# A change to a kernel

A Trainium2 kernel in raw Bass. Each change is traced through the code before it is run; then its result is given, and at the end why.

## The inputs

From the reference program:

~~~python
kernel_name = 'mk_adj_resnorm_d4_adj_r2_1a0648'
~~~

The reference program's inputs, by name, type and shape:

~~~text
x: float32 [3327, 64]
adj: float32 [3327, 3327]
L0_gnn_weights: float32 [4, 64, 64]
L0_gnn_bias: float32 [64]
L1_gnn_t: float32 [1]
L1_gnn_B: float32 [64, 64]
L1_gnn_W1: float32 [65, 128]
L1_gnn_b1: float32 [128]
L1_gnn_W2: float32 [128, 64]
L1_gnn_b2: float32 [64]
L2_gnn_weight: float32 [64, 64]
L2_gnn_bias: float32 [64]
L3_gnn_weight: float32 [64, 64]
L3_gnn_bias: float32 [64]
~~~

## The kernel

This version passes the check below. Parts that the changes do not touch are left out, as marked.

~~~python
import itertools
import struct
from contextlib import ExitStack
import concourse.bass as bass
from concourse import mybir
F32 = mybir.dt.float32
BF16 = mybir.dt.bfloat16
U16 = mybir.dt.uint16
I32 = mybir.dt.int32
U8 = mybir.dt.uint8
ALU = mybir.AluOpType
ACT = mybir.ActivationFunctionType
AX_X = mybir.AxisListType.X
P = 128
N = 3327
D = 64
NB = (N + P - 1) // P
NP = NB * P
HB = NB // 2
EPS = 1e-5
CHUNKS = [(10, 3), (3, 4), (7, 3), (0, 3)]
NC = len(CHUNKS)
PAIRS = NB // 2
CUM = [sum(n for _, n in CHUNKS[:c + 1]) for c in range(NC)]
# ... lines 25 to 30 left out
assert sum(c for _, c in CHUNKS) == HB and NB % 2 == 0
# ... lines 32 to 38 left out
CODES = NB + 1
FIRST_CODES = 14
LATE_STAGES, STAGES = 3, 6
WEIGHT_RING = 6
JOB_ORDER = [6, 7, 0, 1, 2, 3, 4, 5]
PAIRS_IN = {8: 5, 9: 7, 10: 7, 11: 7, 12: 6, 13: 8, 14: 6, 15: 5, 16: 5, 17: 7, 18: 5, 19: 5, 20: 5, 21: 7, 22: 6, 23: 5, 24: 4, 25: 2, 26: 2}
# ... lines 45 to 47 left out
QUARTER = HB * P // 4
HALF_BANKS = [(0, 2, 4, 5), (1, 3, 6, 7)]
NEAR = 0.5
ROOT = 1.39459825
# ... lines 52 to 58 left out
COLS = {}
# ... lines 60 to 66 left out
SLOT = NB * P
# ... lines 68 to 71 left out
ON_VECTOR = (2, 5, 8, 11)
NF = D + 3
KA, KB = 2 * D, D + 16
# ... lines 75 to 84 stand in the diff
BODY = FULL6 * STEP6
XW_GROUPS = [(0, 7), (7, 7), (14, 6), (20, 6)]
def pair_starts(cnt):
    return [0, cnt - 2]
def bf16_parts(v):
    parts = []
    for _ in range(3):
# ... lines 92 to 96 left out
ROOT_PARTS = bf16_parts(struct.unpack("<f", struct.pack("<f", ROOT))[0])
def gnn_kernel(nc, a_blocks, xt, x_nat, wx, early, consts, few, late, tri, out):
    with ExitStack() as ctx:
        def sb(name, shape, dt=F32):
            return ctx.enter_context(nc.sbuf_tensor(name, shape, dt))
        def sem(name):
            return ctx.enter_context(nc.semaphore(name))
        slots = sb("slots", [P, HB * SLOT])
        REGION = NB * D
# ... lines 106 to 108 left out
        tri_sb = sb("tri_sb", [P, 2, P], BF16)
        wide_base = sb("wide_base", [P, 4 * P], U8)
        late_base = sb("late_base", [P, 3 * P], U8)
        codes = nc.dram_tensor("codes", (JOBS, P, CODES * 4 * P), U8, kind="Internal").ap()
        stats = sb("stats", [P, HB, 6])
        small = sb("small", [P, 8, NB])
        cols = sb("cols", [P, 12])
        neg_rs = sb("neg_rs", [P, NB])
        flag_i = sb("flag_i", [1, 1], I32)
        banks = ctx.enter_context(nc.psum_tensor("banks", [P, 8, 512], F32))
        hbias = cols[:, 9:10]
        base_bias = cols[:, 2:3]
        def const(name, rows=P):
            a, b = COLS[name]
            return cst[0:rows, a:b]
        ident = const("ident")
# ... lines 125 to 129 left out
        def words(a, n):
            return work[:, a:a + n]
# ... lines 132 to 135 left out
        def rows(n, h, s0, cnt):
# ... lines 137 to 139 left out
        X0, T1, X2 = -1, 1, 3
# ... lines 141 to 143 left out
        at = 3 * REGION + 3 * D
# ... lines 145 to 151 left out
        own, late_codes = 3 * REGION, REGION + 896
        spl_at = {11: own, 7: own + 192, 4: 768, 0: 1056, 24: own + 576, 17: own + 864, 20: own + 1152, 13: late_codes}
        assert 9 * D == 576 and SPL_W == 96 and 1152 + 4 * SPL_W <= REGION and 1056 + 4 * SPL_W <= REGION
        def split_of(j, cnt=1):
            first = max(b for b in spl_at if b <= j)
            return words(spl_at[first] + (j - first) * SPL_W, cnt * SPL_W).bitcast(BF16).rearrange("p (j c) -> p j c", c=3 * D)
        def steps_between(m):
            done = [range(k * HB + s0, k * HB + s0 + cnt) for k in range(2) for s0, cnt in CHUNKS][:m + 1]
# ... lines 160 to 166 left out
        stage = [words(own + 576 + 256 * n, 256).bitcast(U8) for n in range(LATE_STAGES)] + \
# ... lines 168 to 171 left out
        def stage_of(pair):
            return pair % STAGES if pair < LATE_PAIRS else (pair - LATE_PAIRS) % LATE_STAGES
        def stored_from(n, pairs):
            return 16 * sum(stage_of(pair) == n for pair in range(pairs))
        assert 896 + 768 <= REGION
        def base_of(job):
            c = job % NC
            if job < NC:
# ... lines 180 to 193 stand in the diff
        nf = words(0, NB * D).rearrange("p (b c) -> p b c", c=D)
        at = NB * (D + 1)
        v3 = words(at, REGION).rearrange("p (b c) -> p b c", c=D)
        at += REGION
        ot = words(at, 512)
        agg = words(at + 512, 4 * D).rearrange("p (b c) -> p b c", c=D)
        agg_flat = words(at + 512, 4 * D)
        tmp6 = words(at + 768, 4 * D).rearrange("p (b c) -> p b c", c=D)
        aggt = words(at + 1024, 2 * P)
        parts = words(at + 1280, NB * 6).bitcast(BF16).rearrange("p (b c) -> p b c", c=12)
        assert 1280 + NB * 6 <= 1440 and at + 1952 <= (X2 + 1) * REGION
        x3 = blocks(X2)
        stats6 = words(at + 1440, NB * 6).rearrange("p (b c) -> p b c", c=6)
        SQUARES_AT = at + 1952
        at = (X2 + 1) * REGION - NLATE
        assert SQUARES_AT + FINALS[0][1] * D <= at
        late_sb, lw3, lb3 = words(at, NLATE), words(at, 2 * D), words(at + 2 * D, D)
        t8 = SLOTS6 * SLOT
        ua, ub, va, vb = (slots[0:k, t8 + n * SLOT // 2:t8 + (n + 1) * SLOT // 2].bitcast(BF16)
                          for n, k in enumerate((KA, KB, KA, KB)))
# ... lines 214 to 222 stand in the diff
        sq = [pair_at(t8 + 4 * SLOT + 1024 * n) for n in range(2)]
        assert 1024 * S_PAIRS <= 2 * SLOT
        gen = [slots[:, t8 + 512 * n:t8 + 512 * (n + 1)] for n in range(12)]
        gen_s = gen[11]
        ut, vt, vt2 = (slots[0:NF, t8 + (2 + n) * SLOT:t8 + (3 + n) * SLOT] for n in range(3))
        gu = words(NB * (D + 1), NB * NF).rearrange("p (b c) -> p b c", c=NF)
# ... lines 229 to 243 left out
        prod = sem("chunk_product_done")
        y_rdy = sem("product_in_sbuf")
        bk = sem("product_turned_back")
        freed = sem("chunk_read")
        link = sem("vector_chain")
        ln_c = sem("norm_chain")
        ve = sem("variance_ready")
        rt = sem("root_ready")
        t4, c4, h4, a4, y4 = (sem(f"comm_{n}") for n in ("turned", "turned_in_sbuf", "hidden", "tanh", "read"))
# ... lines 253 to 263 left out
        el = [sem(f"codes_loaded_{part}") for part in ("early", "late")]
        fa = sem("decoded_by_act")
        fv = sem("decoded_by_vector")
        w_used = sem("weights_used")
        c5 = sem("decay_sum_in_sbuf")
        o5 = sem("decay_out")
        y5 = sem("decay_out_read")
        pm_t = sem("deviation_ready")
        pm_r = sem("deviation_turned")
        fl_i = sem("flag_ready")
# ... lines 274 to 280 stand in the diff
        mul_v = sem("times_a_vector")
        mul_p = sem("times_a_pool")
        s_used = sem("s_pairs_used")
        g_done = sem("general_forms_done")
        t_rdy = sem("general_weights_before_a")
# ... lines 286 to 300 left out
        def pairs_of(n):
            first = sum(count for at, count in PAIRS_IN.items() if at < n)
            return list(range(first, first + PAIRS_IN.get(n, 0)))
        def ring_free(eng, u):
            v = u - WEIGHT_RING
            if v < 0:
                if u == WEIGHT_RING - 1:
                    eng.wait_ge(prod, 7 * NC + 3)
# ... lines 309 to 312 left out
        def _(sp):
# ... lines 314 to 332 left out
            for c in range(NC):
                sp.wait_ge(prod, 2 * NC + c + 1)
# ... lines 335 to 341 left out
            for c in range(NC):
                sp.wait_ge(prod, 4 * NC + c + 1)
# ... lines 344 to 350 left out
            for c in range(NC):
                sp.wait_ge(prod, 6 * NC + c + 1)
# ... lines 353 to 355 left out
            def load_codes(half, e):
                first, n = e * FIRST_CODES, code_n[e]
                for c in range(NC):
                    w = CHUNKS[c][1] * P
                    src = codes[NC * (1 - half) + c][:, first * w:(first + n) * w]
                    if c == WIDE:
                        sp.dma_start(code_wide[e], src.rearrange("p (t w) -> p t w", w=w)).then_inc(el[e], 16)
                    else:
                        sp.dma_start(code_narrow[e][:, NARROW.index(c), :, :], src.rearrange("p (t w) -> p t w", w=w)).then_inc(el[e], 16)
            sp.wait_ge(prod, 7 * NC + 1)
            for n in range(STAGES):
# ... lines 367 to 377 stand in the diff
                sp.wait_ge(fa, CODES if e else FIRST_CODES)
                sp.wait_ge(fv, 2 * (CODES if e else FIRST_CODES))
                load_codes(1, e)
                if e == 0:
                    load_rows(3, 0)
            sp.wait_ge(y5, 4)
            sp.dma_start(late_sb, late).then_inc(l_ld, 16)
            wide = slots[:, 0:SLOTS6 * SLOT].rearrange("p (t w) -> p t w", t=2)
            with sp.Fori(2, FULL6) as t:
                sp.wait_ge(a_used, t - 1)
                src = a_blocks[0:FULL6 * STEP6].rearrange("(t b) q p w -> t p (b q) w", b=STEP6)
                sp.dma_start(wide[:, t % 2].rearrange("p (b w) -> p b w", b=STEP6 * RUNS), src[t]).then_inc(ld6, 16)
# ... lines 390 to 392 left out
            first = 0 if FULL6 % 2 == 0 else STEP6
# ... lines 394 to 413 left out
        def over_chunks(eng, body):
            body(0, 0, STEP6, True, STEP6)
            with eng.Fori(0, FULL6 // 2 - 1) as pair:
                body(pair * 2 + 1, 1, STEP6, False, STEP6)
# ... lines 418 to 425 stand in the diff
        def step6(q):
            t, h = divmod(q, PAIRS)
            return t, h, STEP6 if t < FULL6 else REST6
        def form_pair(q, w):
            b = 2 + 2 * (q % FORM_PAIRS)
            return banks[:, b:b + 2, 0:w]
# ... lines 432 to 437 left out
        def _(pool):
            with pool.Fori(0, 5) as g:
                for s in SLOT_ORDER:
                    pool.wait_ge(ld[s], 16 * g + 16)
                    pool.sem_inc(arrived, 1)
# ... lines 443 to 448 stand in the diff
                for q in range(TOTAL6):
                    t, h, cnt = step6(q)
# ... lines 451 to 465 left out
        def _(pe):
            pe.wait_ge(x_ld, 32)
            pe.wait_ge(w_r, 1)
            for n, (b0, cnt) in enumerate(XW_GROUPS):
                for b in range(b0, b0 + cnt):
                    last = pe.matmul(banks[:, 4 + n, (b - b0) * D:(b - b0 + 1) * D], xt_sb[:, b * P:(b + 1) * P], w0,
                                     start=True, stop=True)
                last.then_inc(xw_ps, 1)
            def product(n, c, chunk, all_arrived, operand, order, ready, between):
                s0, cnt = chunk
                pe.wait_ge(arrived, all_arrived)
                pe.wait_ge(y_rdy, n + 1)
                for h in range(PAIRS):
                    if h in between:
                        between[h]()
                    for side in range(2):
# ... lines 482 to 484 left out
                        last = pe.matmul(banks[side * D:(side + 1) * D, c % 2, 0:cnt * P], operand[:, order[at], :],
                                         a_slot[:, s0:s0 + cnt, order[at], :], start=(h == 0), stop=(h == PAIRS - 1))
                last.then_inc(prod, 1)
            def back(n, c, turn):
# ... lines 489 to 491 left out
                for i in range(CHUNKS[c][1]):
                    last = pe.matmul(banks[:, 2 + c % 2, i * w:(i + 1) * w], yt[c % 2][:, i * P:(i + 1) * P],
# ... lines 494 to 559 left out
            def sum4(m, c):
# ... lines 561 to 563 left out
                for i in range(CHUNKS[c][1]):
                    o = banks[:, 6 + c % 2, i * (D + 1):(i + 1) * (D + 1)]
                    pe.matmul(o, yt[c % 2][:, i * P:(i + 1) * P], const("btp"), start=True, stop=False)
                    last = pe.matmul(o[:, 0:D], ht[:, i * P:(i + 1) * P], const("w2"), start=False, stop=True)
# ... lines 568 to 579 left out
            def neighbours(half, t):
                if not half and t in splits_at:
                    pe.wait_ge(spl_rdy, splits_at[t])
                if t == 0:
                    pe.wait_ge(y_rdy, 8 * NC + 1 + half)
                    pe.wait_ge(y4, 2 * NC + 1 + half)
                    pe.wait_ge(c4, 2 * NC + 1)
                    pe.wait_ge(a4, 2 * NC + 1)
                u = half * CODES + t
                pe.wait_ge(fa, u + 1)
                pe.wait_ge(fv, 2 * u + 2)
# ... lines 591 to 593 left out
            def low_parts(half, steps):
                for n, bank in enumerate(HALF_BANKS[half]):
                    for t in steps:
                        side = t % 2
                        last = pe.matmul(banks[side * D:(side + 1) * D, bank, 0:QUARTER], split_of(NB - t)[:, 0, 2 * D:3 * D],
                                         wt[(half * CODES + t) % WEIGHT_RING][:, n * QUARTER:(n + 1) * QUARTER],
                                         start=False, stop=(t >= CODES - 2))
                last.then_inc(w_used, 1)
            def out5(half):
                pe.wait_ge(c5, 4 * (half + 1))
                for n, (b0, cnt) in enumerate(OUT5):
                    for b in range(b0, b0 + cnt):
# ... lines 606 to 612 stand in the diff
                    for step in steps:
                        neighbours(half, step)
# ... lines 615 to 626 stand in the diff
                side = jb % 2
                return pe.matmul(banks[side * D:(side + 1) * D, bank, 0:cnt * P], nf[:, jb, :], s[:, 0:cnt * P],
                                 start=(jb < 2), stop=(jb >= NB - 2))
            def back6(t, cnt, bank):
                pe.wait_ge(e6, t + 3)
                for i in range(cnt):
                    at = i * (D + 1)
                    last = pe.matmul(banks[:, bank, at:at + D + 1], ot[:, i * P:(i + 1) * P], const("unfold"),
                                     start=True, stop=True)
                last.then_inc(b6, 1)
            def turn6(t, cnt, bank):
                pe.wait_ge(z6, t + 1)
                for i in range(cnt // 2):
                    last = pe.transpose(banks[:, bank, i * P:(i + 1) * P], agg_flat[:, i * P:(i + 1) * P], ident)
                last.then_inc(t6, 1)
            def out6(t, cnt, bank):
                pe.wait_ge(c6, t + 1)
                for i in range(cnt // 2):
                    last = pe.matmul(banks[:, bank, i * P:(i + 1) * P], aggt[:, i * P:(i + 1) * P], lw3,
                                     start=True, stop=True)
                last.then_inc(o6, 1)
# ... lines 648 to 651 left out
            def forms(q):
                t, h, cnt = step6(q)
                w = cnt * P
                before = q - FORM_PAIRS
                if before >= 0:
                    if before % PAIRS in ON_VECTOR:
                        pe.wait_ge(mul_v, times_by_vector(before + 1))
                    else:
                        pe.wait_ge(s_rdy, before + 1)
                for u in range(2):
                    jb, o = 2 * h + u, form_pair(q, w)[:, u]
                    pe.matmul(o, ua[:, jb * P:(jb + 1) * P], chunk_of(va, t, w), start=True, stop=False)
                    last = pe.matmul(o, ub[:, jb * P:(jb + 1) * P], chunk_of(vb, t, w), start=False, stop=True)
                last.then_inc(f_done, 1)
            def near(q):
# ... lines 667 to 680 left out
                else:
                    pe.wait_ge(mul_p, times_by_pool(q + 1))
                for u in range(2):
# ... lines 684 to 700 stand in the diff
                for stage in (back6, turn6, out6):
                    stage(FULL6, REST6, FULL6 % 2)
            with pe.Else():
                turned = 0
                for rnd in range(3):
                    pe.wait_ge(nat, rnd + 1)
                    for b0 in range(0, NB, 4):
                        pe.wait_ge(ft_c, turned + 1)
                        for b in range(b0, min(b0 + 4, NB)):
                            last = pe.transpose(banks[0:NF, 4 + turned % RING, (b - b0) * P:(b - b0 + 1) * P],
                                                gu[:, b, :], ident)
                        last.then_inc(ft_t, 1)
                        turned += 1
                pe.wait_ge(ft_c, RING + turned)
                def general(t, par, cnt, first, nxt):
                    for jb in range(NB):
                        pe.wait_ge(t_rdy, t * NB + (jb + RING))
                        for b, v in ((4, vt), (5, vt2)):
                            ins = pe.matmul(banks[:, b, 0:cnt * P], ut[:, jb * P:(jb + 1) * P], chunk_of(v, t, cnt * P),
                                            start=True, stop=True)
                        ins.then_inc(g_done, 1)
# ... lines 722 to 728 left out
                        pe.wait_ge(t_rdy, t * NB + (jb + RING + 1))
# ... lines 730 to 736 left out
        def _(act):
# ... lines 738 to 745 left out
            def root(nb, b0=0):
                act.activation(small[:, 3, b0:b0 + nb], small[:, 2, b0:b0 + nb], ACT.Sqrt).then_inc(rt, 1)
# ... lines 748 to 750 left out
            def store_codes(n, part):
                for pair in pairs_of(n)[part]:
# ... lines 753 to 755 left out
                    act.wait_ge(v_rdy, 2 * pair + 2)
                    to = stage_of(pair)
                    if stored_from(to, pair):
                        act.wait_ge(st_done[to], stored_from(to, pair))
                    act.activation(stage[to][:, 0:2 * w], counts[pair % 3][:, 0:2 * w], ACT.Relu,
                                   bias=cols[:, 3:4], scale=-1.0).then_inc(cv, 1)
                    act.wait_ge(cv, pair + 1)
                    act.dma_start(codes[job][:, (2 * i + 1) * w:(2 * i + 3) * w], stage[to][:, 0:2 * w])\
                        .then_inc(st_done[to], 16)
            for n in range(6 * NC):
                c = n % NC
                if n > 4 * NC:
                    act.wait_ge(ve, n - 4 * NC)
# ... lines 769 to 774 left out
            def turned4(m, c):
                act.wait_ge(t4, m + 1)
                act.copy(xt2, banks[:, 4, 0:2 * P].rearrange("p (q i) -> p q i", i=P)).then_inc(c4, 1)
            def tanh4(m, c):
                w = CHUNKS[c][1] * P
                act.wait_ge(h4, m + 1)
                act.activation(ht[:, 0:w], banks[:, 5, 0:w], ACT.Tanh, bias=hbias).then_inc(a4, 1)
            def decode(u):
                half, t = divmod(u, CODES)
                e, at = divmod(t, FIRST_CODES)
                act.wait_ge(el[e], 64 * (half + 1))
                ring_free(act, u)
                to = wt[u % WEIGHT_RING].bitcast(U16)
                act.activation(to[:, 0:6 * P].rearrange("p (c w) -> p c w", c=2), code_narrow[e][:, 0:2, at, :], ACT.Relu,
                               bias=cols[:, 11:12] if t else base_bias, scale=128.0 if t else -128.0).then_inc(fa, 1)
# ... lines 790 to 796 stand in the diff
                c, n = m % NC, m + 6 * NC
                act.wait_ge(ve, 2 * NC + m)
                root(CHUNKS[(m - 1) % NC][1])
# ... lines 800 to 805 left out
                store_codes(n, slice(None))
            for u in range(3, 2 * CODES):
                half, t = divmod(u, CODES)
                decode(u)
                if u == 5:
                    act.wait_ge(ve, 4 * NC)
# ... lines 812 to 823 stand in the diff
                act.wait_ge(b6, t + 1)
                act.copy(ot[:, 0:cnt * P], banks[:, bank, 0:cnt * P]).then_inc(e6, 1)
            def turned6(t, cnt, bank):
                act.wait_ge(t6, t + 1)
                act.copy(aggt[:, 0:cnt // 2 * P], banks[:, bank, 0:cnt // 2 * P]).then_inc(c6, 1)
            def final_acts(nth):
                b0, nb, transformed = FINALS[nth]
                cols_ = slice(b0, b0 + nb)
                act.wait_ge(y6, transformed)
                act.square(words(SQUARES_AT, nb * D), words(NB * (D + 1) + b0 * D, nb * D)).then_inc(th, 1)
                yield
                act.wait_ge(vr, 2 * nth + 1)
                act.activation(small[:, 1, cols_], small[:, 0, cols_], ACT.Sqrt).then_inc(th, 1)
                yield
                act.wait_ge(vr, 2 * nth + 2)
                act.activation(small[:, 5, cols_], small[:, 4, cols_], ACT.Tanh).then_inc(th, 1)
            def final_root(nth, b0, nb):
                act.wait_ge(ve, 4 * NC + (3 + nth))
# ... lines 842 to 851 left out
            def squares(q):
                t, h, cnt = step6(q)
                w = cnt * P
                act.wait_ge(f_done, q + 1)
                if q >= 2:
                    act.wait_ge(s_rdy, q - 1)
                act.activation(sq[q % 2][:, :, 0:w], form_pair(q, w), ACT.Square, bias=cols[:, 10:11]).then_inc(q_done, 1)
                if t and h == AHEAD6:
                    act.wait_ge(s_used, t * PAIRS)
                    sums6(t - 1, STEP6, (t - 1) % 2)
# ... lines 862 to 873 stand in the diff
                act.wait_ge(s_used, TOTAL6)
                last_acts(FULL6 % 2)
            with act.Else():
                turned = 0
                for dst in (ut, vt, vt2):
                    for b0 in range(0, NB, 4):
                        w = min(4, NB - b0) * P
                        act.wait_ge(ft_t, turned + 1)
                        act.copy(dst[:, b0 * P:b0 * P + w], banks[0:NF, 4 + turned % RING, 0:w]).then_inc(ft_c, 1)
# ... lines 883 to 903 left out
                for _ in final_acts(0):
# ... lines 905 to 908 left out
        def _(dve):
            linked = [0]
            def chain(ins):
# ... lines 912 to 918 stand in the diff
            chain(dve.memset(base_bias, DECODE_BASE))
            chain(dve.memset(cols[:, 3:4], float(CUT)))
            chain(dve.memset(cols[:, 10:11], ROOT - MID))
            dve.wait_ge(x_ld, 32)
            chain(dve.tensor_tensor(w0, w0, wx_sb[:, 1, :], ALU.subtract))
# ... lines 924 to 948 left out
            def norm_parts(y, x, base, nb, roots, b0=0, operand=None):
                n = [0]
                def step(ins):
                    n[0] += 1
                    ins.then_inc(ln_c, 1)
                    dve.wait_ge(ln_c, base + n[0])
# ... lines 955 to 977 left out
            def stats_of(ap, s0, cnt):
                for s in range(s0, s0 + cnt):
                    last = dve.bn_stats(stats[:, s, :], ap[:, (s - s0) * D:(s - s0 + 1) * D])
                return last
# ... lines 982 to 1081 left out
            for m in range(2 * NC):
# ... lines 1083 to 1091 left out
                early = iter(range(2 * CODES)) if m == 2 * NC - 1 else iter(())
# ... lines 1093 to 1097 left out
                dve.wait_ge(bk, m + (6 * NC + 3))
# ... lines 1099 to 1102 left out
                dve.sem_inc(y4, 1)
# ... lines 1104 to 1110 left out
                first, steps = steps_between(m)
# ... lines 1112 to 1120 left out
                for u in itertools.islice(early, 2):
                    decode(u)
                chain(dve.tensor_copy(parts4[:, :, D:2 * D], d))
                dve.tensor_tensor(parts4[:, :, 2 * D:3 * D], d, parts4[:, :, D:2 * D], ALU.subtract).then_inc(spl_rdy, 1)
                count_codes(m + 6 * NC + 1, slice(None))
            def bias5(half):
                x2 = rows(X2, half, 0, HB)
                chain(dve.tensor_tensor(by_block(x2), by_block(x2), const("lb2").unsqueeze(1).to_broadcast([P, HB, D]), ALU.add))
# ... lines 1129 to 1152 stand in the diff
                chain(dve.tensor_scalar(mean, mean, 0.5, None, ALU.mult))
                chain(dve.tensor_tensor(dif, dif, dif, ALU.mult))
                chain(dve.scalar_tensor_tensor(nrm, dif, D / 4.0, nrm, ALU.mult, ALU.add))
                chain(dve.tensor_scalar(var, nrm, 0.25 / D, EPS / 4, ALU.mult, ALU.add))
                dve.sem_inc(ve, 1)
                yield
                chain(dve.tensor_tensor(x, x, mean.unsqueeze(2).to_broadcast([P, nb, D]), ALU.subtract))
                yield
                dve.wait_ge(rt, 4 * NC + 1 + nth)
                inverse_root(b0, b0 + nb, chain)
                chain(dve.tensor_tensor(nrm, nrm, rec, ALU.mult))
                chain(dve.tensor_tensor(nrm, nrm, rec, ALU.mult))
                yield
                chain(dve.tensor_tensor(x, x, rec.unsqueeze(2).to_broadcast([P, nb, D]), ALU.mult))
            for u in early:
                half, t = divmod(u, CODES)
                decode(u)
                if not half and t in (15, 18):
                    bias5(0 if t == 15 else 1)
# ... lines 1172 to 1187 stand in the diff
            chain(dve.scalar_tensor_tensor(dev, dev, -1.0, dev, ALU.mult, ALU.max))
            chain(dve.tensor_tensor(dev[:, NB - 1:NB], dev[:, NB - 1:NB], const("valid"), ALU.mult))
            dve.tensor_reduce(cols[:, 0:1], dev, AX_X, ALU.max).then_inc(pm_t, 1)
            dve.tensor_scalar(mm, bb, MIN_NORM, None, ALU.max)
            chain(dve.tensor_scalar(deg, neg_rs[:, :], -1.0, 1e-8, ALU.mult, ALU.max))
            dve.reciprocal(beta, bb)
# ... lines 1194 to 1206 stand in the diff
                if isinstance(t, int):
                    return ap[:, t * STEP6 * width:(t * STEP6 + cnt) * width]
                return ap[:, 0:FULL6 * STEP6 * width].rearrange("p (t w) -> p t w", t=FULL6)[:, t, :]
            GATHER = 7
            def gather6(t, cnt, bank):
                n = [0]
                def step(ins):
                    n[0] += 1
                    ins.then_inc(gl, 1)
                    dve.wait_ge(gl, t * GATHER + n[0])
                x = by_block(some(t, cnt, region(X2), D))
                o = banks[:, bank, 0:cnt * (D + 1)].rearrange("p (b c) -> p b c", c=D + 1)
                sums, last = o[:, :, 0:D], o[:, :, D]
# ... lines 1220 to 1234 left out
            def read6(t, cnt, bank):
                dve.wait_ge(o6, t + 1)
                dve.tensor_tensor(by_block(some(t, cnt, words(NB * (D + 1), REGION), D)), by_block(banks[:, bank, 0:cnt * D]),
                                  lb3.unsqueeze(1).to_broadcast([P, cnt, D]), ALU.add).then_inc(y6, 1)
# ... lines 1239 to 1243 left out
            def final_parts(nth):
                b0, nb, transformed = FINALS[nth]
                ss, root, rec, vn, tanh = (small[:, i, b0:b0 + nb] for i in (0, 1, 2, 4, 5))
# ... lines 1247 to 1309 left out
            def near(q, early, gather):
# ... lines 1311 to 1327 left out
                if t and h == 12:
                    read6(t - 1, STEP6, (t - 1) % 2)
                if t == FULL6 - 1:
# ... lines 1331 to 1362 stand in the diff
                for q in range(TOTAL6):
                    t, h, _ = step6(q)
                    if h == 0:
                        gather = gather6(t - 1, STEP6, (t - 1) % 2)
                    near(q, early, gather)
                assert next(early, None) is None
# ... lines 1369 to 1371 left out
            with dve.Else():
# ... lines 1373 to 1375 left out
                dve.tensor_copy(gu[:, :, D], nrm).then_inc(nat, 1)
                dve.wait_ge(ft_c, RING + NT)
# ... lines 1378 to 1380 left out
                dve.tensor_copy(gu[:, :, D + 1], nrm).then_inc(nat, 1)
                dve.wait_ge(ft_c, RING + 2 * NT)
                chain(dve.memset(gu[:, :, D + 1:D + 2], 1.0))
                dve.tensor_copy(gu[:, :, D], nrm).then_inc(nat, 1)
# ... lines 1385 to 1388 left out
                def general(t, par, cnt, first, nxt):
                    w = cnt * P
                    with dve.Fori(0, NB) as jb:
                        it = t * NB + jb
                        n = [0]
                        def step(ins):
                            n[0] += 1
                            ins.then_inc(gc, 1)
                            dve.wait_ge(gc, it * KG + n[0])
                        dm, rec, r, root, z, lp, lm, f, qq, mask, tmp = (g[:, 0:w] for g in gen[0:11])
# ... lines 1399 to 1466 left out
        first = COLS[name][0] + col
        consts[row:row + a.shape[0], first:first + a.shape[1]] = a
    eye = np.eye(D, dtype=f32)
    early = np.tile(np.concatenate([eye, w[1], eye, w[2], w[3], np.repeat(g["L1_gnn_B"].T[D - 1:], D, 0)], 1), (2, 1))
# ... lines 1471 to 1473 left out
    for half in (0, D):
        late[half:half + D, half:half + D] = g["L3_gnn_weight"]
    for half in (0, D):
# ... lines 1477 to 1499 left out
~~~

## The check

Each version is built for the chip and then run in the instruction-level simulator with its race detector on. The run must end, and the outputs must be finite and agree with the reference within bounds. A version can fail by a data race, a semaphore race, a deadlock, NaN or inf, wrong values, a read of memory that it has not written, or a refusal by the build. The simulator fills memory that was never written with NaN and refuses most reads of bytes that still belong to an earlier tile.

## Change 1, to the kernel above

~~~diff
--- before.py
+++ after.py
@@ -75,10 +75,16 @@
 HALF_NAT = KB + D
 RING = 4
 TOTAL6 = (FULL6 + 1) * PAIRS
+EARLY = 12
+EARLY_TURNS = [(0, 8), (8, 4)]
+LATE_TURNS = [(12, 8), (20, 6)]
+LATE_RING = 3
 FORM_PAIRS = 3
 S_PAIRS = 6
 AHEAD6 = 4
 LN_STEPS = 11
+PART_PAIRS = ((0, 0), (0, 1), (1, 0), (1, 1), (0, 2), (2, 0))
+EARLY_STEPS = 5 + 1 + 8 + 2 + 12 + 2 + 4
 NORMS5 = [(0, HB), (HB, HB)]
 OUT5 = [(0, 7), (7, 6)]
 FINALS = [(0, (FULL6 - 2) * STEP6, FULL6 - 2), ((FULL6 - 2) * STEP6, 2 * STEP6, FULL6), (FULL6 * STEP6, REST6, FULL6 + 1)]
@@ -180,14 +186,14 @@
                 return wide_base[:, :] if c == WIDE else words(own + (0, 96, 1408)[NARROW.index(c)], 96).bitcast(U8)
             return (late_base[:, :], counts[1][:, 0:4 * P], counts[2][:, 0:3 * P], late_base[:, :])[c]
         assert 2 * 96 <= 3 * D and 1408 + 96 <= REGION
-        code_at = [10 * SLOT, 8 * SLOT]
+        code_at = [8 * SLOT, 10 * SLOT]
         code_n = [FIRST_CODES, CODES - FIRST_CODES]
         code_narrow, code_wide = [], []
         for e in range(2):
             w = 3 * code_n[e] * 96
             code_narrow.append(slots[:, code_at[e]:code_at[e] + w].bitcast(U8).rearrange("p (c t w) -> p c t w", c=3, w=3 * P))
             code_wide.append(slots[:, code_at[e] + w:code_at[e] + w + code_n[e] * P].bitcast(U8).rearrange("p (t w) -> p t w", w=4 * P))
-        ring_at = [10 * SLOT + FIRST_CODES * QUARTER + 2 * QUARTER * n for n in range(5)] + [8 * SLOT + (CODES - FIRST_CODES) * QUARTER]
+        ring_at = [10 * SLOT + (CODES - FIRST_CODES) * QUARTER + 2 * QUARTER * n for n in range(5)] + [8 * SLOT + FIRST_CODES * QUARTER]
         assert ring_at[4] + 2 * QUARTER <= HB * SLOT and ring_at[5] + 2 * QUARTER <= 10 * SLOT
         wt = [slots[:, at:at + 2 * QUARTER].bitcast(BF16) for at in ring_at]
         oh = region(T1)
@@ -214,9 +220,21 @@
         nat_w = NB * HALF_NAT
         natural_f = slots[:, t8 + 2 * SLOT:t8 + 2 * SLOT + nat_w].bitcast(BF16).rearrange("p (b u c) -> p b u c", u=2, c=HALF_NAT)
         nu, nv = natural_f[:, :, 0, :], natural_f[:, :, 1, :]
-        tiles5 = ((va, nu, 0, KA, -2.0), (ua, nv, 0, KA, 1.0), (ub, nu, D, KB, 1.0), (vb, nv, D, KB, -2.0))
-        turns5 = [[(b0, tile) for b0 in range(0, NB, 8) for tile in pair] for pair in (tiles5[:2], tiles5[2:])]
+        early_w = EARLY * HALF_NAT // 2
+        early_nu, early_nv = (ap.bitcast(BF16).rearrange("p (b c) -> p b c", c=HALF_NAT)
+                              for ap in (words(REGION, early_w), slots[:, t8 + EARLY * P // 2:t8 + EARLY * P // 2 + early_w]))
+        early_parts = words(late_codes + 384, EARLY * 6).bitcast(BF16).rearrange("p (b c) -> p b c", c=12)
+        early_r, early_nb = words(late_codes + 384 + EARLY * 6, EARLY), words(late_codes + 384 + EARLY * 7, EARLY)
+        assert early_w <= 896 and EARLY * P // 2 + early_w <= SLOT // 2 and 896 + 384 + EARLY * 8 <= REGION
+        def tiles_of(u, v):
+            return ((va, u, 0, KA, -2.0), (ua, v, 0, KA, 1.0), (ub, u, D, KB, 1.0), (vb, v, D, KB, -2.0))
+        early_turns = [(b0, cnt, tile) for tile in tiles_of(early_nu, early_nv) for b0, cnt in EARLY_TURNS]
+        late_turns = [(b0, cnt, tile) for pair in (0, 2) for b0, cnt in LATE_TURNS for tile in tiles_of(nu, nv)[pair:pair + 2]]
         assert nat_w <= 2 * SLOT
+        def early_bank(n, rows):
+            return banks[0:rows, (0, 2, 4, 5)[n % 4], :].bitcast(BF16)
+        def late_bank(n, rows):
+            return banks[0:rows, (6, 7, 1)[n % LATE_RING], :].bitcast(BF16)
         def pair_at(at):
             return slots[:, at:at + 1024].rearrange("p (u w) -> p u w", u=2)
         st = [pair_at(t8 + 2 * SLOT + 1024 * n) for n in range(S_PAIRS)]
@@ -274,7 +292,11 @@
         nat = sem("features_ready")
         ft_t = sem("features_turned")
         ft_c = sem("features_copied")
-        ft_v = sem("features_copied_vector")
+        e_r = sem("early_norms_ready")
+        pf = sem("early_features_chain")
+        fe_t = sem("early_features_turned")
+        fe_c = sem("early_features_copied")
+        nl = sem("late_features_ready")
         f_done = sem("form_pairs_done")
         q_done = sem("square_pairs_done")
         s_rdy = sem("weight_pairs_before_a")
@@ -367,11 +389,10 @@
                 sp.wait_ge(st_done[n], stored_from(n, JOBS * PAIRS))
             for n in range(JOBS):
                 sp.wait_ge(b8_st[n], 16)
+            load_codes(0, 1)
+            sp.wait_ge(prod, 7 * NC + 3)
             load_codes(0, 0)
-            sp.wait_ge(prod, 7 * NC + 2)
             load_rows(1, 0)
-            sp.wait_ge(prod, 7 * NC + 3)
-            load_codes(0, 1)
             sp.dma_start(a_runs[:, SLOTS6 - 1], a_rows[SLOTS6 - 1]).then_inc(ld[SLOTS6 - 1], 16)
             sp.wait_ge(prod, 8 * NC)
             for e in range(2):
@@ -418,8 +439,6 @@
                 body(pair * 2 + 2, 0, STEP6, False, STEP6)
             body(FULL6 - 1, 1, STEP6, False, REST6)
             body(FULL6, 0, REST6, False, 0)
-        def turned5(stage, n, rows):
-            return banks[0:rows, 2 * stage + n % 2, :].bitcast(BF16)
         def rows_in(t):
             first = 5 * HB + SLOTS6
             return first if isinstance(t, int) and t == 0 else t + (first - 1)
@@ -443,6 +462,39 @@
             for s in (3, 4, 5, 6, 7, 0, 1, 2):
                 pool.wait_ge(ld[s], 16 * 6)
                 pool.sem_inc(arrived, 1)
+            done = [0]
+            def step(ins):
+                done[0] += 1
+                ins.then_inc(pf, 1)
+                pool.wait_ge(pf, done[0])
+            pool.wait_ge(bk, 8 * NC + 2)
+            pool.wait_ge(fa, CODES + FIRST_CODES)
+            pool.wait_ge(fv, 2 * (CODES + FIRST_CODES))
+            pool.wait_ge(e_r, 1)
+            first, norms, beta = nf[:, 0:EARLY, :], small[:, 0, 0:EARLY], small[:, 5, 0:EARLY]
+            step(pool.tensor_tensor(first, x3[:, 0:EARLY, :], beta.unsqueeze(2).to_broadcast([P, EARLY, D]), ALU.mult))
+            step(pool.tensor_copy(early_nu[:, :, 0:D], first))
+            step(pool.tensor_copy(early_nv[:, :, 0:D], early_nu[:, :, 0:D]))
+            step(pool.tensor_copy(early_nu[:, :, D:2 * D], early_nu[:, :, 0:D]))
+            step(pool.tensor_tensor(early_nv[:, :, D:2 * D], first, early_nu[:, :, 0:D], ALU.subtract))
+            assert done[0] == 5
+            step(pool.tensor_tensor(early_nb, norms, beta, ALU.mult))
+            for at, values in ((0, early_nb), (3, beta)):
+                step(pool.tensor_copy(early_parts[:, :, at], values))
+                step(pool.tensor_tensor(early_r, values, early_parts[:, :, at], ALU.subtract))
+                step(pool.tensor_copy(early_parts[:, :, at + 1], early_r))
+                step(pool.tensor_tensor(early_parts[:, :, at + 2], early_r, early_parts[:, :, at + 1], ALU.subtract))
+            step(pool.tensor_scalar(early_parts[:, :, 6:9], early_parts[:, :, 3:6], -0.5, None, ALU.mult))
+            step(pool.tensor_scalar(early_parts[:, :, 9:12], early_parts[:, :, 0:3], -0.5, None, ALU.mult))
+            for i, (a, b) in enumerate(PART_PAIRS):
+                step(pool.tensor_copy(early_nu[:, :, KA + i:KA + i + 7:6], early_parts[:, :, a:a + 4:3]))
+                step(pool.tensor_copy(early_nv[:, :, KA + i:KA + i + 7:6], early_parts[:, :, 6 + b:6 + b + 4:3]))
+            step(pool.memset(early_nu[:, :, KA + 12:KA + 15], 1.0))
+            step(pool.memset(early_nu[:, :, KA + 15:KA + 16], 0.0))
+            for i, part in enumerate(ROOT_PARTS):
+                step(pool.memset(early_nv[:, :, KA + 12 + i:KA + 13 + i], part / 2))
+            step(pool.memset(early_nv[:, :, KA + 15:KA + 16], 0.0))
+            assert done[0] == EARLY_STEPS
             pool.wait_ge(fl_i, 1)
             fast = pool.value_load(flag_i[0:1, 0:1], min_val=0, max_val=1)
             with pool.If(fast != 0):
@@ -606,7 +658,7 @@
                         at = BY_COLUMN.index(b) * P
                         last = pe.matmul(banks[:, HALF_BANKS[half][n], (b - b0) * D:(b - b0 + 1) * D], oh[:, at:at + P], const("lw2"),
                                          start=True, stop=True)
-                last.then_inc(o5, 1)
+                    last.then_inc(o5, 1)
             for half in range(2):
                 for t in range(0, NB, 2):
                     steps = range(t, t + 2 if t + 2 < NB else CODES)
@@ -615,12 +667,18 @@
                     low_parts(half, steps)
                     if half == 0 and t == 0:
                         sum4(2 * NC - 1, NC - 1)
-                    if half == 1 and t == 4:
+                    if half == 1 and t == 2:
                         out5(0)
             out5(1)
+            for n, (b0, cnt, (_, src, off, k, _)) in enumerate(early_turns):
+                pe.wait_ge(pf, 5 if n < 2 * len(EARLY_TURNS) else EARLY_STEPS)
+                pe.wait_ge(fe_c, n - 3) if n >= 4 else pe.wait_ge(y5, 2)
+                for b in range(b0, b0 + cnt):
+                    last = pe.transpose(early_bank(n, k)[:, (b - b0) * P:(b - b0 + 1) * P], src[:, b, off:off + k], tri_sb[:, 1, :])
+                last.then_inc(fe_t, 1)
             pe.wait_ge(l_ld, 16)
             pe.wait_ge(pm_t, 1)
-            pe.transpose(banks[0:1, 2, 0:P], cols[:, 0:1], ident).then_inc(pm_r, 1)
+            pe.transpose(banks[0:1, 3, 0:P], cols[:, 0:1], ident).then_inc(pm_r, 1)
             pe.wait_ge(fl_i, 1)
             fast = pe.value_load(flag_i[0:1, 0:1], min_val=0, max_val=1)
             def aggregate(bank, cnt, jb, s):
@@ -684,17 +742,18 @@
                     last = aggregate(t % 2, cnt, 2 * h + u, st[q % S_PAIRS][:, u])
                 last.then_inc(s_used, 1)
             with pe.If(fast != 0):
-                for stage, copied in enumerate((ft_c, ft_v)):
-                    pe.wait_ge(nat, stage + 1)
-                    for n, (b0, (_, src, off, k, _)) in enumerate(turns5[stage]):
-                        pe.wait_ge(copied, n + RING - 1)
-                        for b in range(b0, min(b0 + 8, NB)):
-                            last = pe.transpose(turned5(stage, n, k)[:, (b - b0) * P:(b - b0 + 1) * P],
-                                                src[:, b, off:off + k], tri_sb[:, 1, :])
-                        last.then_inc(ft_t, 1)
-                pe.wait_ge(ft_c, RING + len(turns5[0]))
-                pe.wait_ge(ft_v, RING + len(turns5[1]))
-                for q in range(AHEAD6):
+                pe.wait_ge(fe_c, len(early_turns))
+                for q in range(2):
+                    forms(q)
+                for n, (b0, cnt, (_, src, off, k, _)) in enumerate(late_turns):
+                    pe.wait_ge(nl, 1) if n < 4 else pe.wait_ge(nat, 1)
+                    if n >= LATE_RING:
+                        pe.wait_ge(ft_c, RING + n - LATE_RING + 1)
+                    for b in range(b0, b0 + cnt):
+                        last = pe.transpose(late_bank(n, k)[:, (b - b0) * P:(b - b0 + 1) * P], src[:, b, off:off + k], tri_sb[:, 1, :])
+                    last.then_inc(ft_t, 1)
+                pe.wait_ge(ft_c, RING + len(late_turns))
+                for q in range(2, AHEAD6):
                     forms(q)
                 for q in range(TOTAL6):
                     near(q)
@@ -790,7 +849,7 @@
             def sums5(half):
                 act.wait_ge(w_used, PAIRS * (half + 1))
                 if half:
-                    act.wait_ge(o5, half)
+                    act.wait_ge(o5, 2 * half)
                 for n in range(2):
                     act.copy(oh[:, n * QUARTER:(n + 1) * QUARTER], banks[:, HALF_BANKS[half][n], 0:QUARTER]).then_inc(c5, 1)
             for m in range(2 * NC):
@@ -812,12 +871,17 @@
                     root(CHUNKS[-1][1])
                 if half and t == 3:
                     sums5(0)
-                if half and t == 16:
+                if half and t == 11:
                     act.wait_ge(ve, 4 * NC + 1)
                     root(NORMS5[0][1], NORMS5[0][0])
             sums5(1)
-            act.wait_ge(ve, 4 * NC + 2)
-            root(NORMS5[1][1], NORMS5[1][0])
+            act.wait_ge(fv, 2 * (CODES + FIRST_CODES))
+            for n, (b0, cnt, (to, _, _, k, factor)) in enumerate(early_turns):
+                act.wait_ge(fe_t, n + 1)
+                act.mul(to[:, b0 * P:(b0 + cnt) * P], early_bank(n, k)[:, 0:cnt * P], factor).then_inc(fe_c, 1)
+                if n == 4:
+                    act.wait_ge(ve, 4 * NC + 2)
+                    root(NORMS5[1][1], NORMS5[1][0])
             act.wait_ge(fl_i, 1)
             fast = act.value_load(flag_i[0:1, 0:1], min_val=0, max_val=1)
             def sums6(t, cnt, bank):
@@ -862,12 +926,13 @@
                 if t and h == 12:
                     turned6(t - 1, STEP6, (t - 1) % 2)
             with act.If(fast != 0):
-                for n, (b0, (dst, _, _, k, factor)) in enumerate(turns5[0]):
-                    w = min(8, NB - b0) * P
+                early = final_acts(0)
+                for q in range(2):
+                    squares(q)
+                for n, (b0, cnt, (to, _, _, k, factor)) in enumerate(late_turns):
                     act.wait_ge(ft_t, n + 1)
-                    act.mul(dst[:, b0 * P:b0 * P + w], turned5(0, n, k)[:, 0:w], factor).then_inc(ft_c, 1)
-                early = final_acts(0)
-                for q in range(TOTAL6):
+                    act.mul(to[:, b0 * P:(b0 + cnt) * P], late_bank(n, k)[:, 0:cnt * P], factor).then_inc(ft_c, 1)
+                for q in range(2, TOTAL6):
                     squares(q)
                     if q // PAIRS == FULL6 - 1 and q % PAIRS in (0, 2, 4):
                         next(early, None)
@@ -912,7 +977,7 @@
                 linked[0] += 1
                 ins.then_inc(link, 1)
                 dve.wait_ge(link, linked[0])
-            for s, n in ((y_rdy, 2), (bk, 2), (freed, 2), (c4, 1), (a4, 1), (y4, 2), (ft_c, RING), (ft_v, RING), (t_rdy, RING),
+            for s, n in ((y_rdy, 2), (bk, 2), (freed, 2), (c4, 1), (a4, 1), (y4, 2), (ft_c, RING), (t_rdy, RING),
                          (e6, 2), (b6, 1)):
                 dve.sem_inc(s, n)
             chain(dve.memset(cols[:, 11:12], DECODE))
@@ -1129,24 +1194,24 @@
             def sums5(half):
                 dve.wait_ge(w_used, PAIRS * (half + 1))
                 if half:
-                    dve.wait_ge(o5, half)
+                    dve.wait_ge(o5, 2 * half)
                 for n in range(2, 4):
                     dve.tensor_copy(oh[:, n * QUARTER:(n + 1) * QUARTER], banks[:, HALF_BANKS[half][n], 0:QUARTER]).then_inc(c5, 1)
             def read5(half):
-                dve.wait_ge(o5, half + 1)
                 for n, (b0, cnt) in enumerate(OUT5):
+                    dve.wait_ge(o5, 2 * half + n + 1)
                     o = rows(X2, half, b0, cnt)
                     dve.tensor_tensor(o, banks[:, HALF_BANKS[half][n], 0:cnt * D], o, ALU.add).then_inc(y5, 1)
+                    dve.wait_ge(y5, 2 * half + n + 1)
+                    last = stats_of(o, b0, cnt)
+                chain(last)
             nrm = small[:, 0, :]
-            def norm5(nth, read):
+            def norm5(nth):
                 b0, nb = NORMS5[nth]
-                x, flat = x3[:, b0:b0 + nb, :], words((X2 + 1) * REGION + b0 * D, nb * D)
+                x = x3[:, b0:b0 + nb, :]
                 dif, var, std, rec, mean, nrm = (small[:, i, b0:b0 + nb] for i in (1, 2, 3, 4, 7, 0))
                 def col(i):
                     return stats[:, 0:nb, i]
-                dve.wait_ge(y5, read)
-                chain(stats_of(flat, 0, nb))
-                yield
                 dve.tensor_tensor(mean, col(1), col(4), ALU.add)
                 dve.tensor_tensor(dif, col(1), col(4), ALU.subtract)
                 chain(dve.tensor_tensor(nrm, col(2), col(5), ALU.add))
@@ -1172,16 +1237,19 @@
                 if half:
                     if t == 3:
                         sums5(0)
-                    if t == 8:
+                    if t == 6:
                         read5(0)
-                    if t == 10:
-                        norming = norm5(0, 2)
-                    if t in (10, 12, 14, 17, 19):
+                        norming = norm5(0)
+                    if t in (7, 9, 12, 14):
                         next(norming, None)
+                    if t == 15:
+                        chain(dve.tensor_scalar(small[:, 1, 0:EARLY], small[:, 0, 0:EARLY], -1.0, 1.0, ALU.mult, ALU.add))
+                        dve.reciprocal(small[:, 5, 0:EARLY], small[:, 1, 0:EARLY]).then_inc(e_r, 1)
             sums5(1)
             read5(1)
-            for _ in norm5(1, 4):
+            for _ in norm5(1):
                 pass
+            dve.wait_ge(pf, EARLY_STEPS)
             nrm, bb, dev, mm, deg, beta, g1, bg1 = (small[:, i, :] for i in range(8))
             dve.tensor_scalar(bb, nrm, -1.0, 1.0, ALU.mult, ALU.add)
             chain(dve.tensor_scalar(dev, nrm, -float(D), None, ALU.add))
@@ -1194,13 +1262,20 @@
             chain(dve.reciprocal(deg, deg))
             dve.wait_ge(l_ld, 16)
             dve.wait_ge(pm_r, 1)
-            chain(dve.tensor_reduce(cols[0:1, 1:2], banks[0:1, 2, 0:P], AX_X, ALU.max))
+            chain(dve.tensor_reduce(cols[0:1, 1:2], banks[0:1, 3, 0:P], AX_X, ALU.max))
             chain(dve.tensor_scalar(cols[0:1, 2:3], cols[0:1, 1:2], NEAR, None, ALU.is_le))
             dve.tensor_copy(flag_i[:, :], cols[0:1, 2:3]).then_inc(fl_i, 1)
             dve.tensor_tensor(g1, mm, deg, ALU.mult)
             nb_ = dev
-            dve.tensor_tensor(nf, x3, beta.unsqueeze(2).to_broadcast([P, NB, D]), ALU.mult)
-            chain(dve.tensor_tensor(nb_, nrm, beta, ALU.mult))
+            later = slice(EARLY, NB)
+            dve.tensor_tensor(nb_, nrm, beta, ALU.mult)
+            chain(dve.tensor_tensor(nf[:, later, :], x3[:, later, :], beta[:, later].unsqueeze(2).to_broadcast([P, NB - EARLY, D]),
+                                    ALU.mult))
+            chain(dve.tensor_copy(nu[:, later, 0:D], nf[:, later, :]))
+            dve.tensor_copy(nv[:, later, 0:D], nu[:, later, 0:D])
+            dve.tensor_copy(nu[:, later, D:2 * D], nu[:, later, 0:D])
+            dve.tensor_tensor(nv[:, later, D:2 * D], nf[:, later, :], nu[:, later, 0:D], ALU.subtract).then_inc(nl, 1)
+            dve.wait_ge(nl, 1)
             dve.wait_ge(fl_i, 1)
             fast = dve.value_load(flag_i[0:1, 0:1], min_val=0, max_val=1)
             def some(t, cnt, ap, width):
@@ -1331,32 +1406,24 @@
                     next(early, None)
             with dve.If(fast != 0):
                 saved = linked[0]
-                chain(dve.tensor_copy(nu[:, :, 0:D], nf))
-                dve.tensor_copy(nv[:, :, 0:D], nu[:, :, 0:D])
-                dve.tensor_copy(nu[:, :, D:2 * D], nu[:, :, 0:D])
-                dve.tensor_tensor(nv[:, :, D:2 * D], nf, nu[:, :, 0:D], ALU.subtract).then_inc(nat, 1)
-                dve.wait_ge(nat, 1)
                 chain(dve.tensor_tensor(nf[:, :, D - 1], nb_, beta, ALU.add))
-                r = tmp6.rearrange("p b c -> p (b c)")[:, 0:NB]
-                for at_, src in ((0, nb_), (3, beta)):
-                    chain(dve.tensor_copy(parts[:, :, at_], src))
-                    chain(dve.tensor_tensor(r, src, parts[:, :, at_], ALU.subtract))
-                    chain(dve.tensor_copy(parts[:, :, at_ + 1], r))
-                    chain(dve.tensor_tensor(parts[:, :, at_ + 2], r, parts[:, :, at_ + 1], ALU.subtract))
-                dve.tensor_scalar(parts[:, :, 6:9], parts[:, :, 3:6], -0.5, None, ALU.mult)
-                chain(dve.tensor_scalar(parts[:, :, 9:12], parts[:, :, 0:3], -0.5, None, ALU.mult))
-                for i, (a, b) in enumerate(((0, 0), (0, 1), (1, 0), (1, 1), (0, 2), (2, 0))):
-                    dve.tensor_copy(nu[:, :, KA + i:KA + i + 7:6], parts[:, :, a:a + 4:3])
-                    dve.tensor_copy(nv[:, :, KA + i:KA + i + 7:6], parts[:, :, 6 + b:6 + b + 4:3])
-                dve.memset(nu[:, :, KA + 12:KA + 15], 1.0)
-                dve.memset(nu[:, :, KA + 15:KA + 16], 0.0)
+                parts_, nu_, nv_ = parts[:, later], nu[:, later], nv[:, later]
+                r = tmp6.rearrange("p b c -> p (b c)")[:, 0:NB - EARLY]
+                for at_, src in ((0, nb_[:, later]), (3, beta[:, later])):
+                    chain(dve.tensor_copy(parts_[:, :, at_], src))
+                    chain(dve.tensor_tensor(r, src, parts_[:, :, at_], ALU.subtract))
+                    chain(dve.tensor_copy(parts_[:, :, at_ + 1], r))
+                    chain(dve.tensor_tensor(parts_[:, :, at_ + 2], r, parts_[:, :, at_ + 1], ALU.subtract))
+                dve.tensor_scalar(parts_[:, :, 6:9], parts_[:, :, 3:6], -0.5, None, ALU.mult)
+                chain(dve.tensor_scalar(parts_[:, :, 9:12], parts_[:, :, 0:3], -0.5, None, ALU.mult))
+                for i, (a, b) in enumerate(PART_PAIRS):
+                    dve.tensor_copy(nu_[:, :, KA + i:KA + i + 7:6], parts_[:, :, a:a + 4:3])
+                    dve.tensor_copy(nv_[:, :, KA + i:KA + i + 7:6], parts_[:, :, 6 + b:6 + b + 4:3])
+                dve.memset(nu_[:, :, KA + 12:KA + 15], 1.0)
+                dve.memset(nu_[:, :, KA + 15:KA + 16], 0.0)
                 for i, part in enumerate(ROOT_PARTS):
-                    dve.memset(nv[:, :, KA + 12 + i:KA + 13 + i], part / 2)
-                dve.memset(nv[:, :, KA + 15:KA + 16], 0.0).then_inc(nat, 1)
-                for n, (b0, (dst, _, _, k, factor)) in enumerate(turns5[1]):
-                    w = min(8, NB - b0) * P
-                    dve.wait_ge(ft_t, len(turns5[0]) + n + 1)
-                    dve.tensor_scalar(dst[:, b0 * P:b0 * P + w], turned5(1, n, k)[:, 0:w], factor, None, ALU.mult).then_inc(ft_v, 1)
+                    dve.memset(nv_[:, :, KA + 12 + i:KA + 13 + i], part / 2)
+                dve.memset(nv_[:, :, KA + 15:KA + 16], 0.0).then_inc(nat, 1)
                 chain(dve.scalar_tensor_tensor(g1, g1, C3, beta, ALU.mult, ALU.mult))
                 chain(dve.tensor_tensor(bg1, bb, g1, ALU.mult))
                 early = final_parts(0)
~~~

### Trace

1. Hunks in order.
   - Constants: EARLY=12, turn lists, PART_PAIRS, EARLY_STEPS.
   - `code_at` and `ring_at`: codes e=0 move to 8*SLOT, e=1 to 10*SLOT.
   - Views: `early_nu`, `early_nv`, `early_parts`, early banks (0,2,4,5), late banks (6,7,1).
   - Semaphores: `ft_v` removed; `e_r`, `pf`, `fe_t`, `fe_c`, `nl` added.
   - SP: reordered code loads. Pool: 34 chained steps building the first 12 blocks.
   - PE: `o5` per bank, `out5(0)` at t=2, early turns, flag transpose in bank 3, `forms(0)` and `forms(1)` before the late turns.
   - ACT: early muls, root at t=11, `squares(0)` and `squares(1)` before the late muls.
   - DVE: stats inside `read5`, four norm stages, early beta, late natural tiles, no turn copies.

2. Code placement. e=0 takes 14*416 = 5824 words from 8*SLOT; ring slot 5 follows and ends at 6656 = 2*SLOT. e=1 takes 13*416 = 5408 from 10*SLOT; five ring slots end at 9568, below 9984. Product 7 frees slots 10-12 at prod 7*NC+1 and slots 7-9 at 7*NC+3. `load_codes(0, 1)` follows the first wait and `load_codes(0, 0)` the second, so the placement is covered. Each load adds 64 to its own `el[e]`, matching `64 * (half + 1)`. The printed DVE decode at m=7 comes with bk at 8*NC+2, after all products. ACT's first three decodes are in left-out lines.

3. Does `out5(0)` at t=2 close a cycle? PE finishes steps 2 and 3, then needs c5 >= 4. ACT and DVE each run `sums5(0)` right after decoding t=3, which PE has already been able to use. No cycle. Each `out5` adds two to `o5`, so `sums5(1)` at 2 is right, and `read5` asks for 1,2 then 3,4.

4. Norm stages. `read5` waits for `y5` before its stats, covers rows 0-6 and 7-12, and chains the last. With the stats stage gone, `norm5` needs four calls: t=7 raises `ve`, t=9 subtracts, t=12 takes the root, t=14 multiplies. ACT takes the root at t=11 after `ve`. Everything is chained before t=15 computes `small[:, 5, 0:EARLY]`. Closed.

5. Pool steps: 5+1+8+2+12+2+4 = 34, matching both asserts. All operands are in SBUF, which GpSimd can reach. Each step waits on `pf`, satisfying the Trainium skill's GPSIMD page, where consecutive Pool instructions do not synchronize the cores. Norms and beta are inputs from `e_r`; DVE rewrites them only after pf 34.

6. Early addresses. `nf[:, 0:12]` is work words 0..768, below the splits at 768 and 1056. `early_nu` is 1664..2528, below `late_codes` = 2560. `early_parts` starts at 2944, after the four splits there, and its scratch ends at 3040. `early_nv` is 768..1632 inside slot 8; the early part of `ua` ends at 768. Early `va`, `ub` and `vb` end at 4096, 2432 and 5760, all in codes e=0. Pool waits for fa 41 and fv 82, exactly the end of the second half's first 14 codes. Closed.

7. Early turns. The first four read columns 0:128, complete at pf 5; the others wait for 34. Banks 0 and 2 are free at y5 2, banks 4 and 5 at c5 4; from n=4 `fe_c` at n-3 frees the reused bank. Eight bf16 blocks fill 2048 bytes. ACT stops at n=4 for `ve`, which DVE raises after `out5(1)`, issued earlier by PE. No cycle. Bank 3 is read by `read5(1)` before `pm_t`, and the flag reduction finishes before `fl_i`.

8. Early forms. q=0 and q=1 use jb 0..3 and columns 0..512, inside 12 blocks, in banks 2-5, all released by fe_c 8. Late turns use 6, 7 and 1, already read. Late `ua` writes overwrite `early_nv` only after PE has waited for fe_c 8. These uses close.

9. Are the late natural tiles safe now that q=0 and q=1 run ahead? `natural_f = slots[:, t8 + 2 * SLOT:t8 + 2 * SLOT + nat_w]` and `st = [pair_at(t8 + 2 * SLOT + 1024 * n) ...]` share a base. One block holds 288 bf16 = 144 words, so late blocks 12..25 cover offsets 1728..3744. st[0] is 0..1024, disjoint. st[1] is 1024..2048, and with w=512 its second half is 1536..2048: it overlaps blocks 12, 13 and part of 14 in 1728..2048.

10. What held st[1] back before? PE waited for all of `ft_c` and `ft_v` before any form, and ACT squared only afterwards. Thus q_done 2 implied that every transpose had read its source. DVE also had `dve.wait_ge(ft_t, len(turns5[0]) + n + 1)`; that is removed.

11. New order. PE runs `forms(0)` and `forms(1)`, then the late turns. ACT runs `squares(0)` and `squares(1)` before its first `act.wait_ge(ft_t, n + 1)`, so q_done reaches 2 with no late transpose necessarily done. DVE finishes late natural columns with `.then_inc(nat, 1)`, chains g1 and bg1, and enters `near(0)`, `near(1)`. PE turns n=4 and n=5 start only after `pe.wait_ge(nat, 1)` and read `src[:, b, off:off + k]` for blocks 12..19. Turn n=4 also waits for ft_c RING+2 and n=5 for RING+3. No printed DVE wait after `nat` mentions `ft_t`, `ft_c` or `f_done` of a later form.

12. Who writes st[1]? Forms reuse waits for `s_rdy` or `mul_v`, squares reuse of `sq` waits for `s_rdy`, and `aggregate` reads `st[q % S_PAIRS]`. The weight pair is therefore produced from `sq[1]` and form pair 1 before its multiplication by A. The lines inside DVE `near` are left out and unchanged; in the earlier order they needed no wait on the turns. `forms(2)`, the first form behind the turns, is not an input of pair 1. The write of st[1] can overlap PE reads in turns 4 and 5, a write against reads in SBUF.

13. The Else branch also loses cover: PE writes banks 4 and 5 after `nat` without waiting for fe_c 7 and 8. That matters only if the flag is zero. The `nl` wait and the late bf16 residues close in the fast branch: `nu` is chained before its copies and `nat` trails all tail columns.

14. Weighing. Counts, semaphores, banks and early placement hold. The riskiest access is st[1] over late natural blocks 12-14, previously ordered through all turns and now released by q_done 2. Only an unseen wait inside `near` could close it. A data race is the expected first failure.

Verdict before the run: it fails with a data race (chance of passing: 27 in 100).

### Result

The version failed with a data race.

~~~text
RaceCondition: Single-core race (core 0)
WRITE(slots) without proper synchronization with prior op READ(slots) which is PE instruction #1734, but this WRITE is only synchronized with PE instructions through #1733.
Prior Instruction I-2734 :  PE Matmult wait:S[late_features_ready]>=1 out=[dt.bfloat16@banks_set+6144:[[8192, 128], [1, 128]]] in=[dt.bfloat16@tri_sb_set+128:[[256, 128], [1, 128]], dt.bfloat16@slots_set+70016:[[86528, 128], [1, 128]]] start_tensor_calc=True stop_tensor_calc=True is_transpose=True tile_size=(128, 128) tile_position=(0, 0) 
Current Instruction I-8009 : DVE TensorScalarPtr wait:S[square_pairs_done]>=2 out=[dt.float32@slots_set+34304:[[43264, 128], [1, 1024]]] in=[dt.float32@slots_set+40960:[[43264, 128], [1, 1024]], 1.7604343026086882, dt.float32@banks_set+2048:[[4096, 128], [1, 1024]]] op0=AluOpType.add reverse0=False op1=AluOpType.mult reverse1=False apply_transpose=False is_tensor_scalar_addr=False is_scalar_tensor_tensor=True is_tensor_tensor_scan=False negate_second_output=False  update:S[weight_pairs_before_a]++1
~~~

## Trying a fix

Steps 9 to 12 found it: I-8009 writes st[1] at word 34304 after square_pairs_done 2, while I-2734 reads late block 12 at word 35008 (bf16 70016). DVE must wait for all eight late turns. The Else branch of step 13 lacks fe_c, so it gets that wait.

~~~diff
--- before.py
+++ after.py
@@ -761,4 +761,5 @@
                     stage(FULL6, REST6, FULL6 % 2)
             with pe.Else():
+                pe.wait_ge(fe_c, len(early_turns))
                 turned = 0
                 for rnd in range(3):
@@ -1428,4 +1429,5 @@
                 chain(dve.tensor_tensor(bg1, bb, g1, ALU.mult))
                 early = final_parts(0)
+                dve.wait_ge(ft_t, len(late_turns))
                 for q in range(TOTAL6):
                     t, h, _ = step6(q)
~~~

The count 8 on ft_t comes after every transpose that reads late blocks, so the st writes follow them. No cycle forms: the turns need nl and nat, already raised by DVE, and ACT's copies, which follow squares of pairs 0 and 1. The Else wait counts eight ACT copies issued before the branch. What remains is a second fault hidden behind this one, most likely in left-out lines of near or of Pool's loop. Chance of passing: 82 in 100.

The patched version passed the check.

The run confirms that the race is gone; the patched version was not run on a chip. The `ft_t` wait cures the fault, but with more order than needed. "DVE must wait for all eight late turns" is false: blocks 12 to 14 are last read by turn 5, so a count of 6 guards `st[1]`, and `st[0]` needs none. DVE's part of pair 0 no longer overlaps the turns. No run tested the Else wait alone.

## Why change 1 failed

The message gives the deciding rule: a write must be synchronized with the earlier read of the same bytes. Before the change PE waited for all of `ft_c` and `ft_v` before any form, and DVE waited on `ft_t` in its own turn copies.

A chip would be exposed too. The Trainium skill's architecture page says engines synchronize only through semaphores, and turns 4 and 5 start only after `nat`, close to this write; corruption is possible there, but no chip run shows it.

The trace in hindsight. The forecast was right. Steps 9 to 11 decided it: shared base, blocks 12 to 14 inside `st[1]`, and q_done 2 no longer implying the turns. Step 12 named "PE reads in turns 4 and 5"; the message reports turn 0, whose read was equally unordered, so that account was incomplete. Step 8 is false: "banks 2-5, all released by fe_c 8". `early_bank` never uses bank 3, which is released by `fl_i`.

Steps 12 and 14 rested on left-out lines of `near`; the message settles them, since it finds the write ordered only behind PE work before the first late turn. Step 13's Else doubt is met in the patched version by `pe.wait_ge(fe_c, len(early_turns))`; on the printed lines nothing else orders ACT's last reads of banks 4 and 5 there, though left-out lines may matter, and no result shows that the branch was taken. Step 14's "banks" that "hold" are therefore settled for the fast branch only.

To carry over. When work is moved ahead of a phase that used to finish first, list every buffer that the moved work and its consumers read or write, and intersect its word ranges with those that the delayed phase still reads or writes. Wherever they overlap and either side writes, check that a wait still orders the two.
